# A change to a kernel

A Trainium2 kernel in raw Bass. Each change is traced through the code before it is run; then its result is given, and at the end why.

## The inputs

The reference program's inputs, by name, type and shape:

~~~text
x: float32 [4, 256, 256]
ctx_512: float32 [4, 256, 64]
L0_attn_Wq: float32 [256, 256]
L0_attn_Wk: float32 [256, 256]
L0_attn_Wv: float32 [256, 256]
L0_attn_Wo: float32 [256, 256]
L0_attn_rms_w: float32 [256]
L0_xattn_W_k: float32 [64, 64]
L0_xattn_b_k: float32 [64]
L0_xattn_ln_gamma: float32 [256]
L0_xattn_ln_beta: float32 [256]
L0_ffn_Wr: float32 [256, 8]
L0_ffn_We: float32 [8, 256, 256]
L0_ffn_be: float32 [8, 256]
~~~

## The kernel

This version passes the check below.

~~~python
from contextlib import ExitStack
import numpy as np
import concourse.bass as bass
from concourse import mybir
F32 = mybir.dt.float32
F32R = mybir.dt.float32r
U32 = mybir.dt.uint32
ALU = mybir.AluOpType
ACT = mybir.ActivationFunctionType
AX_X = mybir.AxisListType.X
P = 128
B, T, D = 4, 256, 256
TILES = T // P
KC = D // P
H, DH = 16, 16
GROUPS = H * DH // P
PAIRS = 4
QUADS = H // 4
ROT = DH // 4
DC = 64
E, TOP = 8, 2
UNITS = TILES * E // 2
LN_EPS, RMS_EPS, SIM_EPS = 1e-5, 1e-5, 1e-6
SIM_SCALE = T ** -0.5
FRONT_STEPS, BACK_STEPS = 2, 14
C_IDENT = 0
C_COS = C_IDENT + P
C_SIN = C_COS + TILES * ROT
C_KDEC = C_SIN + TILES * 2 * ROT
C_QDEC = C_KDEC + H
C_PAR = C_QDEC + GROUPS * P
C_BLOCK = C_PAR + 4
C_IOTA = C_BLOCK + P
C_ALL = C_IOTA + E
def shape_constants():
    f = np.float32
    start = 2.0 ** (-2.0 ** (-(np.log2(H) - 3)))
    slopes = np.array([start * start ** i for i in range(H)], f)
    r = np.exp(-slopes.astype(np.float64))
    pos = np.arange(P)
    c = np.zeros((P, C_ALL), f)
    c[:, C_IDENT:C_IDENT + P] = np.eye(P, dtype=f)
    freq = (f(1.0 / 1024.0) ** np.linspace(0.0, 1.0, ROT, dtype=f)).astype(f)
    theta = (np.arange(T, dtype=f)[:, None] * freq[None, :]).astype(f).astype(np.float64)
    cos = np.cos(theta).reshape(TILES, P, ROT).transpose(1, 0, 2)
    sin = np.sin(theta).reshape(TILES, P, ROT).transpose(1, 0, 2)
    c[:, C_COS:C_SIN] = cos.reshape(P, -1)
    c[:, C_SIN:C_KDEC] = np.stack([sin, -sin], axis=2).reshape(P, -1)
    c[:, C_KDEC:C_QDEC] = r[None, :] ** (P - 1.0 - pos[:, None])
    head_of_row = np.arange(P) // DH
    for g in range(GROUPS):
        c[:, C_QDEC + g * P:C_QDEC + (g + 1) * P] = r[g * 8 + head_of_row][:, None] ** (pos[None, :] + 1.0)
    c[:, C_PAR:C_BLOCK] = (head_of_row[:, None] % 4) == np.arange(4)[None, :]
    c[:, C_BLOCK:C_IOTA] = head_of_row[:, None] == head_of_row[None, :]
    c[:, C_IOTA:] = np.arange(E)[None, :]
    diff = pos[None, :] - pos[:, None]
    decay = np.where(diff[:, None, :] >= 0, r[None, :, None] ** np.maximum(diff, 0)[:, None, :], 0.0)
    return c, decay.astype(f).reshape(P, H * P)
class Count:
    def __init__(self, each):
        self.each, self.n, self.i = each, 0, 0
    def begin(self, i):
        self.i, self.n = i, 0
    def tick(self):
        self.n += 1
        return 1
    def now(self):
        return self.i * self.each + self.n
def decoder_layer(nc, x, ctx, wq, wk, wv, wo, rms_w, w_k, b_k, ln_gamma, ln_beta, wr, we, be,
                  consts, decay, out):
    with ExitStack() as stack:
        def sb(name, shape, dt=F32):
            return stack.enter_context(nc.sbuf_tensor(name, shape, dt))
        def sem(name):
            return stack.enter_context(nc.semaphore(name))
        cst = sb("cst", [P, C_ALL])
        dec = sb("dec", [P, H, P])
        w_qkv = sb("w_qkv", [P, KC, 3 * D])
        w_qkv_s = [sb(f"w_qkv_{n}", [P, KC, 3 * D], F32R) for n in ("hi", "lo")]
        w_o = sb("w_o", [P, KC, D])
        rms_col = sb("rms_col", [P, KC])
        w_ctx = sb("w_ctx", [DC, DC])
        w_ctxT = sb("w_ctxT", [DC, DC])
        b_ctx = sb("b_ctx", [DC, 1])
        gam = sb("gam", [P, T])
        bet = sb("bet", [P, T])
        w_r = sb("w_r", [P, KC, E])
        w_r_s = [sb(f"w_r_{n}", [P, KC, E], F32R) for n in ("hi", "lo")]
        w_e = sb("w_e", [P, KC, E * D])
        w_e_s = [sb(f"w_e_{n}", [P, KC, E * D], F32R) for n in ("hi", "lo")]
        b_e = sb("b_e", [E, D])
        nhalf = sb("nhalf", [P, 2])
        onescol = sb("onescol", [P, 1])
        ident = cst[:, C_IDENT:C_IDENT + P]
        xin = sb("xin", [P, TILES, D])
        xres = sb("xres", [P, TILES, D])
        cin = sb("cin", [P, TILES, DC])
        ctxT = sb("ctxT", [DC, T])
        kvT = sb("kvT", [DC, T])
        kv = sb("kv", [P, TILES, DC])
        stats = [sb(f"stats{n}", [P, TILES, 6]) for n in range(4)]
        mv = [sb(f"mv{n}", [P, TILES, 2]) for n in range(4)]
        ve = [sb(f"ve{n}", [P, TILES]) for n in range(4)]
        rs = [sb(f"rs{n}", [P, TILES]) for n in range(4)]
        norm = [sb(f"norm{n}", [P, TILES, D]) for n in range(3)]
        h1T = [sb(f"h1T_{n}", [P, KC, T], F32R) for n in ("hi", "lo")]
        qk = sb("qk", [P, TILES, 2 * D])
        rot_a = sb("rot_a", [P, TILES, 2 * H, 2, ROT])
        rot_b = sb("rot_b", [P, TILES, 2 * H, 2, ROT])
        vpad = sb("vpad", [P, TILES, H, 2 * DH])
        qx = sb("qx", [P, TILES, GROUPS, 4, P])
        kT = sb("kT", [P, TILES, GROUPS, P])
        kd = sb("kd", [P, D])
        qd = sb("qd", [P, GROUPS, P])
        state = sb("state", [P, GROUPS, P])
        probs = sb("probs", [P, TILES, H, P])
        attT = sb("attT", [P, TILES, GROUPS, P])
        sqT = sb("sqT", [P, TILES, GROUPS, P])
        rms_ve = sb("rms_ve", [P, TILES])
        rms_rs = sb("rms_rs", [P, TILES])
        x1 = sb("x1", [P, TILES, D])
        pT = sb("pT", [P, KC, T])
        pkvT = sb("pkvT", [DC, T])
        sim_b = sb("sim_b", [P, TILES])
        z = sb("z", [P, TILES, T])
        zg = sb("zg", [P, TILES, T])
        zb = sb("zb", [P, TILES, T])
        zmax = sb("zmax", [P, TILES])
        nmax = sb("nmax", [P, TILES])
        ez = sb("ez", [P, TILES, T])
        esum = sb("esum", [P, TILES])
        rsum = sb("rsum", [P, TILES])
        x2 = sb("x2", [P, TILES, D])
        h3T = [sb(f"h3T_{n}", [P, KC, T], F32R) for n in ("hi", "lo")]
        lg = sb("lg", [P, TILES, E])
        top = sb("top", [P, TILES, 8])
        idx = sb("idx", [P, TILES, 8], U32)
        idxf = sb("idxf", [P, TILES, TOP])
        onehot = sb("onehot", [P, TOP, TILES, E])
        gdiff = sb("gdiff", [P, TILES])
        gexp = sb("gexp", [P, TILES])
        gden = sb("gden", [P, TILES])
        gw = sb("gw", [P, TOP, TILES])
        gpart = sb("gpart", [P, TOP, TILES, E])
        gate = sb("gate", [P, TILES, E])
        gateT = sb("gateT", [E, T])
        acc = sb("acc", [P, TILES, D])
        outb = sb("outb", [P, TILES, D])
        bank = [stack.enter_context(nc.psum_tensor(f"bank{n}", [P, 512], F32)) for n in range(6)]
        ebank = [stack.enter_context(nc.psum_tensor(f"ebank{n}", [P, 512], F32)) for n in range(2)]
        s_x, s_ctx = sem("x_loaded"), sem("ctx_loaded")
        s_cst, s_dec, s_wqkv, s_wo, s_wx, s_gb, s_wr, s_be = (
            sem(f"{n}_loaded") for n in ("consts", "decay", "wqkv", "wo", "wctx", "gamma_beta", "wr", "be"))
        s_we = [sem(f"we{k}_loaded") for k in range(KC)]
        s_const = sem("pool_consts_ready")
        s_hi, s_lo = sem("weights_high_parts"), sem("weights_low_parts")
        s_wqkv_hi, s_wqkv_lo = sem("wqkv_high_parts"), sem("wqkv_low_parts")
        v_front, v_back = sem("vector_front_step"), sem("vector_back_step")
        s_wo_scaled = sem("wo_scaled")
        s_wctxT_ps, s_wctxT = sem("wctxT_in_psum"), sem("wctxT_ready")
        s_var = [sem(f"ln{n}_variance") for n in (1, 2, 3)]
        s_rstd = [sem(f"ln{n}_rstd") for n in (1, 2, 3)]
        s_norm = [sem(f"ln{n}_normalized") for n in (1, 2, 3)]
        s_nT_ps = [sem(f"ln{n}_transposed") for n in (1, 2, 3)]
        s_nT = [sem(f"ln{n}_T_on_sbuf") for n in (1, 2, 3)]
        s_nT_lo = [sem(f"ln{n}_T_low_part") for n in (1, 2, 3)]
        s_xres = sem("residual_copied")
        s_qkv_ps, s_qk, s_v = sem("qkv_in_psum"), sem("qk_on_sbuf"), sem("v_on_sbuf")
        s_rb, s_rot, s_kd = sem("rotary_cross_terms"), sem("rotated"), sem("k_decayed")
        s_qkT_ps, s_qkT, s_qd = sem("qkT_in_psum"), sem("qkT_on_sbuf"), sem("q_decayed")
        s_st_ps, s_st = sem("state_in_psum"), sem("state_masked")
        s_sc_ps, s_sc = sem("scores_in_psum"), sem("scores_decayed")
        s_at_ps, s_at = sem("attention_in_psum"), sem("attention_on_sbuf")
        s_ss, s_y = sem("square_sums"), sem("attention_projected")
        s_rms_var, s_rms_rstd, s_x1 = sem("rms_variance"), sem("rms_rstd"), sem("x1_ready")
        s_c_ps, s_c = sem("context_step_in_psum"), sem("context_step_on_sbuf")
        s_pk_ps, s_pk = sem("pkv_in_psum"), sem("pkv_on_sbuf")
        s_sim = sem("similarity_in_psum")
        s_sv, s_sr, s_sb = sem("sim_variance"), sem("sim_rstd"), sem("sim_shift")
        s_z, s_nm, s_ez, s_x2 = (sem("sim_normalized"), sem("sim_negmax"), sem("sim_exp"), sem("x2_ready"))
        s_lg, s_gd, s_ge, s_gate = sem("logits"), sem("gate_difference"), sem("gate_exp"), sem("gates_ready")
        s_gT_ps, s_gT, s_gb_ps, s_acc = (sem("gatesT_in_psum"), sem("gatesT_on_sbuf"),
                                         sem("expert_bias_in_psum"), sem("accumulator_ready"))
        s_ex, s_exd = sem("expert_pair_in_psum"), sem("expert_products_added")
        s_st0, s_st1 = sem("tile0_stored"), sem("tile1_stored")
        block = stack.enter_context(nc.Block())
        def passes(eng, body):
            body(0, True, False, False)
            body(1, True, True, False)
            with eng.Fori(2, B) as i:
                body(i, True, True, True)
            body(B, False, True, True)
            body(B + 1, False, False, True)
        @block.sync
        def _(sp):
            def load_x(i):
                sp.dma_start(xin[:], x[i].rearrange("(t p) d -> p t d", p=P)).then_inc(s_x, 16)
            load_x(0)
            for n, w in enumerate((wq, wk, wv)):
                sp.dma_start(w_qkv[:, :, n * D:(n + 1) * D], w.rearrange("(c p) n -> p c n", p=P)).then_inc(s_wqkv, 16)
            sp.dma_start(dec[:], decay.rearrange("p (h n) -> p h n", h=H)).then_inc(s_dec, 16)
            for c in range(KC):
                sp.dma_start(w_e[:, c].rearrange("p (e f) -> p e f", e=E),
                             we.rearrange("e (c p) f -> p c e f", p=P)[:, c]).then_inc(s_we[c], 16)
            def body(i, front, back, rest):
                if front and back:
                    sp.wait_ge(s_norm[0], TILES * i)
                    sp.wait_ge(s_xres, i)
                    load_x(i)
                    sp.wait_ge(s_c_ps, 3 * (i - 1) + 1)
                    sp.dma_start(cin[:], ctx[i].rearrange("(t p) d -> p t d", p=P)).then_inc(s_ctx, 16)
                for t, done in ((0, s_st0), (1, s_st1)):
                    if rest:
                        b = i - 2
                        sp.wait_ge(s_exd, E * (TILES * b + t + 1))
                        sp.dma_start(out[b].rearrange("(t p) d -> p t d", p=P)[:, t, :], outb[:, t, :]).then_inc(done, 16)
            passes(sp, body)
            sp.wait_ge(s_st0, 16 * B)
            sp.wait_ge(s_st1, 16 * B)
        @block.gpsimd
        def _(pool):
            nc.gpsimd.memset(nhalf[:], -0.5).then_inc(s_const, 1)
            nc.gpsimd.memset(onescol[:], 1.0).then_inc(s_const, 1)
            nc.gpsimd.memset(vpad[:], 0.0).then_inc(s_const, 1)
            pool.wait_ge(s_const, 3)
            def rsqrt(dst, src, i, ready, done, each=1):
                pool.wait_ge(ready, each * (i + 1))
                nc.gpsimd.tensor_tensor(dst[:], src[:], nhalf[:], ALU.pow).then_inc(done, 1)
            def body(i, front, back, rest):
                if front:
                    rsqrt(rs[0], ve[0], i, s_var[0], s_rstd[0])
                if back:
                    rsqrt(rs[3], ve[3], i - 1, s_sv, s_sr)
                for t in range(TILES if front else 0):
                    pool.wait_ge(s_qk, TILES * i + t + 1)
                    v = qk[:, t, :].rearrange("p (h a r) -> p h a r", a=2, r=DH // 2)
                    for a in range(2):
                        at = C_SIN + (t * 2 + a) * ROT
                        sin = cst[:, at:at + ROT].unsqueeze(1).to_broadcast([P, 2 * H, ROT])
                        nc.gpsimd.tensor_tensor(rot_b[:, t, :, a, :], v[:, :, 1 - a, 0:ROT], sin,
                                                ALU.mult).then_inc(s_rb, 1)
                if front:
                    pool.wait_ge(s_rot, TILES * i + 1)
                    kdec = cst[:, C_KDEC:C_KDEC + H].unsqueeze(2).to_broadcast([P, H, DH])
                    nc.gpsimd.tensor_tensor(kd[:].rearrange("p (h d) -> p h d", h=H),
                                            qk[:, 0, D:].rearrange("p (h d) -> p h d", h=H), kdec,
                                            ALU.mult).then_inc(s_kd, 1)
                if back:
                    rsqrt(rs[2], ve[2], i - 1, s_var[2], s_rstd[2])
                if front and not back:
                    for c in range(KC):
                        pool.wait_ge(s_hi, 1 + c + 1)
                        nc.gpsimd.tensor_tensor(w_e_s[1][:, c], w_e[:, c], w_e_s[0][:, c].bitcast(F32),
                                                ALU.subtract).then_inc(s_lo, 1)
                if front:
                    rsqrt(rms_rs, rms_ve, i, s_rms_var, s_rms_rstd, TILES)
                    rsqrt(rs[1], ve[1], i, s_var[1], s_rstd[1])
            passes(pool, body)
        @block.scalar
        def _(act):
            act.dma_start(cst[:], consts).then_inc(s_cst, 16)
            act.dma_start(cin[:], ctx[0].rearrange("(t p) d -> p t d", p=P)).then_inc(s_ctx, 16)
            act.dma_start(w_ctx[:], w_k).then_inc(s_wx, 16)
            act.dma_start(b_ctx[:], b_k.rearrange("(p a) -> p a", a=1)).then_inc(s_wx, 16)
            act.dma_start(w_o[:], wo.rearrange("(c p) n -> p c n", p=P)).then_inc(s_wo, 16)
            for c in range(KC):
                act.dma_start(rms_col[:, c:c + 1], rms_w[c * P:(c + 1) * P].rearrange("(p a) -> p a", a=1)).then_inc(s_wo, 16)
            act.dma_start(gam[:], ln_gamma.partition_broadcast(P)).then_inc(s_gb, 16)
            act.dma_start(bet[:], ln_beta.partition_broadcast(P)).then_inc(s_gb, 16)
            act.dma_start(w_r[:], wr.rearrange("(c p) e -> p c e", p=P)).then_inc(s_wr, 16)
            act.dma_start(b_e[:], be).then_inc(s_be, 16)
            act.wait_ge(s_wqkv, 48)
            act.copy(w_qkv_s[0][:], w_qkv[:]).then_inc(s_wqkv_hi, 1)
            act.wait_ge(s_wctxT_ps, 1)
            act.copy(w_ctxT[:], bank[5][0:DC, 0:DC]).then_inc(s_wctxT, 1)
            act.wait_ge(s_cst, 16)
            act.wait_ge(s_wx, 32)
            act.wait_ge(s_const, 3)
            def body(i, front, back, rest):
                j = i - 1
                def transposed(n, b, banks, dst):
                    for t in range(TILES):
                        act.wait_ge(s_nT_ps[n], TILES * b + t + 1)
                        act.copy(dst[:, :, t * P:(t + 1) * P],
                                 banks[t][:, 0:D].rearrange("p (c n) -> p c n", c=KC)).then_inc(s_nT[n], 1)
                def values_queries_keys(t):
                    act.wait_ge(s_qkv_ps, TILES * i + t + 1)
                    act.copy(qk[:, t, :], bank[t][:]).then_inc(s_qk, 1)
                    vp = vpad[:, t].rearrange("p (k a) n -> p k (a n)", a=2)
                    for a in range(2):
                        o = nc.scalar.copy(vp[:, :, a * 48:a * 48 + DH],
                                           bank[2 + t][:, 0:D].rearrange("p (k a n) -> p k a n", a=2, n=DH)[:, :, a, :])
                    o.then_inc(s_v, 1)
                def softmax_exp(t):
                    act.wait_ge(s_nm, TILES * j + t + 1)
                    act.activation(ez[:, t], zb[:, t], ACT.Exp, bias=nmax[:, t:t + 1],
                                   accum_out=esum[:, t:t + 1]).then_inc(s_ez, 1)
                def head_queries(t):
                    act.wait_ge(s_qkT_ps, TILES * i + t + 1)
                    act.copy(kT[:, t], bank[t][:, D:].rearrange("p (g n) -> p g n", g=GROUPS))
                    for k in range(4):
                        o = act.activation(qx[:, t, :, k, :], bank[t][:, 0:D].rearrange("p (g n) -> p g n", g=GROUPS),
                                           ACT.Copy, scale=cst[:, C_PAR + k:C_PAR + k + 1])
                    o.then_inc(s_qkT, 1)
                if back:
                    transposed(1, j, bank[4:6], pT)
                if front:
                    transposed(0, i, bank[0:2], h1T[0])
                if back:
                    for t in range(TILES):
                        act.wait_ge(s_pk_ps, TILES * j + t + 1)
                        act.activation(pkvT[:, t * P:(t + 1) * P], bank[2 + t][0:DC, 0:P], ACT.Copy,
                                       scale=SIM_SCALE).then_inc(s_pk, 1)
                if front:
                    act.wait_ge(s_c_ps, 3 * i + 1)
                    act.copy(ctxT[:], bank[5][0:DC, 0:T]).then_inc(s_c, 1)
                    act.wait_ge(s_x, 16 * (i + 1))
                    if back:
                        act.wait_ge(s_x1, TILES * i)
                    act.copy(xres[:], xin[:]).then_inc(s_xres, 1)
                if back:
                    act.wait_ge(s_sb, i)
                    for t in range(TILES):
                        act.activation(z[:, t], bank[4][:, t * T:(t + 1) * T], ACT.Identity, bias=sim_b[:, t:t + 1],
                                       scale=rs[3][:, t:t + 1]).then_inc(s_z, 1)
                if front:
                    values_queries_keys(0)
                    act.wait_ge(s_c_ps, 3 * i + 2)
                    act.activation(kvT[:], bank[5][0:DC, 0:T], ACT.Identity, bias=b_ctx[:]).then_inc(s_c, 1)
                for t in range(TILES if back else 0):
                    softmax_exp(t)
                if front:
                    values_queries_keys(1)
                    act.wait_ge(s_c_ps, 3 * i + 3)
                    act.copy(kv[:], bank[5][:, 0:TILES * DC].rearrange("p (t d) -> p t d", t=TILES)).then_inc(s_c, 1)
                    head_queries(0)
                if back:
                    transposed(2, j, ebank, h3T[0])
                if front:
                    head_queries(1)
                if front and not back:
                    act.wait_ge(s_wr, 16)
                    act.copy(w_r_s[0][:], w_r[:]).then_inc(s_hi, 1)
                    for c in range(KC):
                        act.wait_ge(s_we[c], 16)
                        act.copy(w_e_s[0][:, c], w_e[:, c]).then_inc(s_hi, 1)
                if back:
                    act.wait_ge(s_gd, i)
                    act.activation(gexp[:], gdiff[:], ACT.Exp).then_inc(s_ge, 1)
                    act.wait_ge(s_gT_ps, i)
                    act.copy(gateT[:], ebank[1][0:E, 0:T]).then_inc(s_gT, 1)
                for t in range(TILES if front else 0):
                    act.wait_ge(s_at_ps, TILES * i + t + 1)
                    src = bank[t][:, 0:D].rearrange("p (g n) -> p g n", g=GROUPS)
                    act.activation(sqT[:, t], src, ACT.Square)
                    act.copy(attT[:, t], src).then_inc(s_at, 1)
            passes(act, body)
        @block.vector
        def _(dve):
            vf, vb = Count(FRONT_STEPS), Count(BACK_STEPS)
            def ln_stats(n, src, ready):
                for t in range(TILES):
                    nc.vector.bn_stats(stats[n][:, t, :], src(t))
                dve.drain()
                for t in range(TILES):
                    nc.vector.bn_aggr(mv[n][:, t, :], stats[n][:, t, :])
                dve.drain()
                nc.vector.tensor_scalar(ve[n][:], mv[n][:, :, 1], SIM_EPS if n == 3 else LN_EPS, None,
                                        ALU.add).then_inc(ready, 1)
            def ln_apply(n, src, b):
                dve.wait_ge(s_rstd[n], b + 1)
                for t in range(TILES):
                    nc.vector.tensor_scalar(norm[n][:, t, :], src[:, t, :], mv[n][:, t, 0:1], rs[n][:, t:t + 1],
                                            ALU.subtract, ALU.mult).then_inc(s_norm[n], 1)
            def low_parts(n, b, banks, dst):
                for t in range(TILES):
                    dve.wait_ge(s_nT[n], TILES * b + t + 1)
                    cols = slice(t * P, (t + 1) * P)
                    nc.vector.tensor_tensor(dst[1][:, :, cols], banks[t][:, 0:D].rearrange("p (c n) -> p c n", c=KC),
                                            dst[0][:, :, cols].bitcast(F32), ALU.subtract).then_inc(s_nT_lo[n], 1)
            def add_experts(b, u):
                t, q = divmod(u, E // 2)
                dve.wait_ge(s_ex, UNITS * b + u + 1)
                for k in range(2):
                    e = 2 * q + k
                    last = e == E - 1
                    if last and not (isinstance(b, int) and b == 0):
                        dve.wait_ge(s_st0 if t == 0 else s_st1, 16 * b)
                    nc.vector.scalar_tensor_tensor(
                        out=outb[:, t, :] if last else acc[:, t, :], in0=ebank[q % 2][:, k * D:(k + 1) * D],
                        scalar=gate[:, t, e:e + 1], in1=acc[:, t, :], op0=ALU.mult,
                        op1=ALU.add).then_inc(s_exd, 1)
                    if not last:
                        dve.wait_ge(s_exd, E * TILES * b + 2 * u + k + 1)
            def body(i, front, back, rest):
                j = i - 1
                vf.begin(i)
                vb.begin(j)
                def rotate(t):
                    dve.wait_ge(s_qk, TILES * i + t + 1)
                    rows = qk[:, t, :].rearrange("p (h r) -> p h r", r=DH // 2)[:, :, 0:ROT]
                    cos = cst[:, C_COS + t * ROT:C_COS + (t + 1) * ROT].unsqueeze(1).to_broadcast([P, 4 * H, ROT])
                    ra = rot_a[:, t].rearrange("p h a r -> p (h a) r")
                    rb = rot_b[:, t].rearrange("p h a r -> p (h a) r")
                    nc.vector.tensor_tensor(ra, rows, cos, ALU.mult).then_inc(v_front, vf.tick())
                    dve.wait_ge(v_front, vf.now())
                    dve.wait_ge(s_rb, 2 * (TILES * i + t + 1))
                    nc.vector.tensor_tensor(rows, ra, rb, ALU.add).then_inc(s_rot, 1)
                def softmax_input(t):
                    dve.wait_ge(s_z, TILES * j + t + 1)
                    nc.vector.tensor_tensor(zg[:, t], z[:, t], gam[:], ALU.mult)
                    dve.drain()
                    nc.vector.tensor_tensor_reduce(out=zb[:, t], in0=zg[:, t], in1=bet[:], scale=1.0,
                                                   scalar=-3.0e38, op0=ALU.add, op1=ALU.max,
                                                   accum_out=zmax[:, t:t + 1]).then_inc(v_back, vb.tick())
                    dve.wait_ge(v_back, vb.now())
                    nc.vector.tensor_scalar(nmax[:, t:t + 1], zmax[:, t:t + 1], -1.0, None,
                                            ALU.mult).then_inc(s_nm, 1)
                def residual2(t):
                    dve.wait_ge(s_ez, TILES * j + t + 1)
                    nc.vector.reciprocal(rsum[:, t:t + 1], esum[:, t:t + 1]).then_inc(v_back, vb.tick())
                    dve.wait_ge(v_back, vb.now())
                    nc.vector.scalar_tensor_tensor(out=x2[:, t, :], in0=ez[:, t], scalar=rsum[:, t:t + 1],
                                                   in1=x1[:, t, :], op0=ALU.mult, op1=ALU.add).then_inc(s_x2, 1)
                def decay_scores(t):
                    for n in range(QUADS):
                        dve.wait_ge(s_sc_ps, QUADS * (TILES * i + t) + n + 1)
                        nc.vector.tensor_tensor(probs[:, t, 4 * n:4 * n + 4, :],
                                                bank[2 + n][:].rearrange("p (h n) -> p h n", h=4),
                                                dec[:, 4 * n:4 * n + 4, :], ALU.mult).then_inc(s_sc, 1)
                def route():
                    dve.wait_ge(s_lg, i)
                    nc.vector.tensor_copy(lg[:], ebank[0][:, 0:TILES * E].rearrange("p (t e) -> p t e", e=E))
                    dve.drain()
                    for t in range(TILES):
                        nc.vector.max(top[:, t, :], lg[:, t, :]).then_inc(v_back, vb.tick())
                    dve.wait_ge(v_back, vb.now())
                    nc.vector.tensor_tensor(gdiff[:], top[:, :, 1], top[:, :, 0], ALU.subtract).then_inc(s_gd, 1)
                    for t in range(TILES):
                        nc.vector.max_index(idx[:, t, :], top[:, t, :], lg[:, t, :]).then_inc(v_back, vb.tick())
                    dve.wait_ge(v_back, vb.now())
                    nc.vector.tensor_copy(idxf[:], idx[:, :, 0:TOP]).then_inc(v_back, vb.tick())
                    dve.wait_ge(v_back, vb.now())
                    iota = cst[:, C_IOTA:C_IOTA + E].unsqueeze(1).to_broadcast([P, TILES, E])
                    for k in range(TOP):
                        nc.vector.tensor_tensor(onehot[:, k], iota, idxf[:, :, k:k + 1].to_broadcast([P, TILES, E]),
                                                ALU.is_equal)
                    dve.wait_ge(s_ge, i)
                    nc.vector.tensor_scalar(gden[:], gexp[:], 1.0, None, ALU.add).then_inc(v_back, vb.tick())
                    dve.wait_ge(v_back, vb.now())
                    nc.vector.reciprocal(gw[:, 0, :], gden[:]).then_inc(v_back, vb.tick())
                    dve.wait_ge(v_back, vb.now())
                    nc.vector.tensor_tensor(gw[:, 1, :], gexp[:], gw[:, 0, :], ALU.mult).then_inc(v_back, vb.tick())
                    dve.wait_ge(v_back, vb.now())
                    for k in range(TOP):
                        nc.vector.tensor_tensor(gpart[:, k], onehot[:, k],
                                                gw[:, k, :].unsqueeze(2).to_broadcast([P, TILES, E]),
                                                ALU.mult).then_inc(v_back, vb.tick())
                    dve.wait_ge(v_back, vb.now())
                    nc.vector.tensor_tensor(gate[:], gpart[:, 0], gpart[:, 1], ALU.add).then_inc(s_gate, 1)
                def late(u):
                    if rest:
                        add_experts(i - 2, u)
                def soon(u):
                    if back:
                        add_experts(j, u)
                if front:
                    dve.wait_ge(s_x, 16 * (i + 1))
                    ln_stats(0, lambda t: xin[:, t, :], s_var[0])
                late(4)
                if front:
                    ln_apply(0, xin, i)
                if front and not back:
                    dve.wait_ge(s_wqkv_hi, 1)
                    nc.vector.tensor_tensor(w_qkv_s[1][:], w_qkv[:], w_qkv_s[0][:].bitcast(F32),
                                            ALU.subtract).then_inc(s_wqkv_lo, 1)
                    dve.wait_ge(s_cst, 16)
                late(5)
                if front:
                    low_parts(0, i, bank[0:2], h1T)
                if back:
                    dve.wait_ge(s_sim, i)
                    ln_stats(3, lambda t: bank[4][:, t * T:(t + 1) * T], s_sv)
                late(6)
                if back:
                    dve.wait_ge(s_sr, i)
                    nc.vector.scalar_tensor_tensor(out=sim_b[:], in0=mv[3][:, :, 0], scalar=-1.0, in1=rs[3][:],
                                                   op0=ALU.mult, op1=ALU.mult).then_inc(s_sb, 1)
                if front and not back:
                    dve.wait_ge(s_wo, 16 * (1 + KC))
                    for c in range(KC):
                        nc.vector.tensor_scalar(w_o[:, c, :], w_o[:, c, :], rms_col[:, c:c + 1], None,
                                                ALU.mult).then_inc(s_wo_scaled, 1)
                    dve.wait_ge(s_gb, 32)
                if back:
                    softmax_input(0)
                    softmax_input(1)
                if front:
                    rotate(0)
                if back:
                    residual2(0)
                    residual2(1)
                    dve.wait_ge(s_x2, TILES * i)
                    ln_stats(2, lambda t: x2[:, t, :], s_var[2])
                if front:
                    rotate(1)
                late(7)
                if back:
                    ln_apply(2, x2, j)
                if front:
                    if not back:
                        dve.wait_ge(s_dec, 16)
                if back:
                    low_parts(2, j, ebank, h3T)
                if front:
                    decay_scores(0)
                    dve.wait_ge(s_qkT, TILES * i + 2)
                    if back:
                        dve.wait_ge(s_at_ps, TILES * i)
                    nc.vector.tensor_tensor(qd[:], bank[1][:, 0:D].rearrange("p (g n) -> p g n", g=GROUPS),
                                            cst[:, C_QDEC:C_QDEC + D].rearrange("p (g n) -> p g n", g=GROUPS),
                                            ALU.mult).then_inc(s_qd, 1)
                    dve.wait_ge(s_st_ps, i + 1)
                    nc.vector.tensor_tensor(state[:], bank[0][:, 0:D].rearrange("p (g n) -> p g n", g=GROUPS),
                                            cst[:, C_BLOCK:C_BLOCK + P].unsqueeze(1).to_broadcast([P, GROUPS, P]),
                                            ALU.mult).then_inc(s_st, 1)
                if back:
                    route()
                if front and not back:
                    dve.wait_ge(s_hi, 1)
                    nc.vector.tensor_tensor(w_r_s[1][:], w_r[:], w_r_s[0][:].bitcast(F32), ALU.subtract).then_inc(s_lo, 1)
                if front:
                    decay_scores(1)
                if back:
                    dve.wait_ge(s_gb_ps, i)
                    nc.vector.tensor_tensor(acc[:], x2[:], ebank[0][:].rearrange("p (t n) -> p t n", t=TILES),
                                            ALU.add).then_inc(s_acc, 1)
                    dve.wait_ge(s_acc, i)
                soon(0)
                if front:
                    for t in range(TILES):
                        dve.wait_ge(s_ss, TILES * i + t + 1)
                        nc.vector.tensor_scalar(rms_ve[:, t:t + 1], bank[4 + t][:, 0:1], 1.0 / D, RMS_EPS,
                                                ALU.mult, ALU.add).then_inc(s_rms_var, 1)
                    dve.wait_ge(s_rms_rstd, i + 1)
                    dve.wait_ge(s_xres, i + 1)
                    for t in range(TILES):
                        dve.wait_ge(s_y, TILES * i + t + 1)
                        nc.vector.scalar_tensor_tensor(out=x1[:, t, :], in0=bank[2 + t][:, 0:D],
                                                       scalar=rms_rs[:, t:t + 1], in1=xres[:, t, :],
                                                       op0=ALU.mult, op1=ALU.add).then_inc(s_x1, 1)
                    dve.wait_ge(s_x1, TILES * i + 2)
                    ln_stats(1, lambda t: x1[:, t, :], s_var[1])
                soon(1)
                if front:
                    ln_apply(1, x1, i)
                soon(2)
                soon(3)
                if not front and not back:
                    return
                assert (not front or vf.n == vf.each) and (not back or vb.n == vb.each), (vf.n, vb.n)
            passes(dve, body)
        @block.tensor
        def _(pe):
            pe.wait_ge(s_cst, 16)
            pe.wait_ge(s_wx, 32)
            pe.transpose(bank[5][0:DC, 0:DC], w_ctx[:], ident[0:DC, 0:DC]).then_inc(s_wctxT_ps, 1)
            pe.wait_ge(s_wctxT, 1)
            def split_product(dst, a, b, a_cols, b_cols):
                parts = [(0, 0), (1, 0), (0, 1)]
                for n, (ka, kb) in enumerate(parts):
                    for c in range(KC):
                        mm = pe.matmul(dst, a[ka][:, c, a_cols], b[kb][:, c, b_cols],
                                       start=(n == 0 and c == 0), stop=(n == 2 and c == KC - 1))
                return mm
            def transposes(n, b, banks):
                for t in range(TILES):
                    pe.wait_ge(s_norm[n], TILES * b + t + 1)
                    for c in range(KC):
                        mm = pe.transpose(banks[t][:, c * P:(c + 1) * P], norm[n][:, t, c * P:(c + 1) * P], ident)
                    mm.then_inc(s_nT_ps[n], 1)
            def body(i, front, back, rest):
                j = i - 1
                first = isinstance(i, int) and i == 0
                def expert_unit(there, b, u):
                    if not there:
                        return
                    t, q = divmod(u, E // 2)
                    if u == 0:
                        pe.wait_ge(s_acc, b + 1)
                    elif u >= 2:
                        pe.wait_ge(s_exd, 2 * (UNITS * b + u - 1))
                    split_product(ebank[q % 2][:], h3T, w_e_s, slice(t * P, (t + 1) * P),
                                  slice(2 * q * D, 2 * (q + 1) * D)).then_inc(s_ex, 1)
                def qkv(t):
                    pe.wait_ge(s_nT_lo[0], TILES * i + t + 1)
                    cols = slice(t * P, (t + 1) * P)
                    split_product(bank[t][:], h1T, w_qkv_s, cols, slice(0, 2 * D))
                    pe.wait_ge(s_c, 3 * i + 1 + t)
                    split_product(bank[2 + t][:, 0:D], h1T, w_qkv_s, cols, slice(2 * D, 3 * D)).then_inc(s_qkv_ps, 1)
                def scores(t):
                    pe.wait_ge(s_qkT, TILES * i + t + 1)
                    for g in range(GROUPS):
                        for half in range(2):
                            n = 2 * g + half
                            if t > 0:
                                pe.wait_ge(s_sc, QUADS * (TILES * i + t - 1) + n + 1)
                            rows = slice(64 * half, 64 * half + 64)
                            pe.matmul(bank[2 + n][:], kT[rows, t, g, :], qx[rows, t, g, :, :],
                                      start=True, stop=True).then_inc(s_sc_ps, 1)
                def attend(t):
                    if t == 0:
                        pe.wait_ge(s_st, i + 1)
                    else:
                        pe.wait_ge(s_qd, i + 1)
                    for g in range(GROUPS):
                        for par in range(2):
                            for q in range(PAIRS):
                                h = g * 8 + q * 2 + par
                                if h % 4 == 0:
                                    pe.wait_ge(s_sc, QUADS * (TILES * i + t) + h // 4 + 1)
                                mm = pe.matmul(bank[t][32 * q:32 * q + 32, g * P:(g + 1) * P], vpad[:, t, h, :],
                                               probs[:, t, h, :],
                                               start=(par == 0), stop=(par == 1 and t == 0))
                        if t == 1:
                            for q in range(PAIRS):
                                mm = pe.matmul(bank[t][32 * q:32 * q + 32, g * P:(g + 1) * P],
                                               state[:, g, 32 * q:32 * q + 32], qd[:, g, :], start=False, stop=True)
                    mm.then_inc(s_at_ps, 1)
                def project(t):
                    pe.wait_ge(s_at, TILES * i + t + 1)
                    for g in range(GROUPS):
                        mm = pe.matmul(bank[4 + t][:, 0:1], sqT[:, t, g, :], onescol[:],
                                       start=(g == 0), stop=(g == GROUPS - 1))
                    mm.then_inc(s_ss, 1)
                    for g in range(GROUPS):
                        mm = pe.matmul(bank[2 + t][:, 0:D], attT[:, t, g, :], w_o[:, g, :],
                                       start=(g == 0), stop=(g == GROUPS - 1))
                    mm.then_inc(s_y, 1)
                def late(u):
                    expert_unit(rest, i - 2, u)
                def soon(u):
                    expert_unit(back, j, u)
                late(4)
                late(5)
                if back:
                    transposes(1, j, bank[4:6])
                if front:
                    pe.wait_ge(s_ctx, 16 * (i + 1))
                    transposes(0, i, bank[0:2])
                if back:
                    pe.wait_ge(s_c, 3 * i)
                    for t in range(TILES):
                        pe.wait_ge(s_nT[1], TILES * j + t + 1)
                        for c in range(TILES):
                            mm = pe.matmul(bank[2 + t][0:DC, 0:P], kv[:, c, :], pT[:, c, t * P:(t + 1) * P],
                                           start=(c == 0), stop=(c == TILES - 1))
                        mm.then_inc(s_pk_ps, 1)
                if front:
                    for t in range(TILES):
                        mm = pe.transpose(bank[5][0:DC, t * P:(t + 1) * P], cin[:, t, :], ident)
                    mm.then_inc(s_c_ps, 1)
                if back:
                    for t in range(TILES):
                        pe.wait_ge(s_pk, TILES * j + t + 1)
                        mm = pe.matmul(bank[4][:, t * T:(t + 1) * T], pkvT[:, t * P:(t + 1) * P], kvT[:], start=True, stop=True)
                    mm.then_inc(s_sim, 1)
                late(6)
                if front:
                    if first:
                        pe.wait_ge(s_wqkv_lo, 1)
                    qkv(0)
                    pe.matmul(bank[5][0:DC, 0:T], w_ctxT[:], ctxT[:], start=True, stop=True).then_inc(s_c_ps, 1)
                    qkv(1)
                    for t in range(TILES):
                        mm = pe.transpose(bank[5][:, t * DC:(t + 1) * DC], kvT[:, t * P:(t + 1) * P], ident[0:DC, 0:DC])
                    mm.then_inc(s_c_ps, 1)
                    for t in range(TILES):
                        pe.wait_ge(s_rot, TILES * i + t + 1)
                        for b in range(2 * GROUPS):
                            mm = pe.transpose(bank[t][:, b * P:(b + 1) * P], qk[:, t, b * P:(b + 1) * P], ident)
                        mm.then_inc(s_qkT_ps, 1)
                        if t == 0:
                            late(7)
                else:
                    late(7)
                if back:
                    if rest:
                        pe.wait_ge(s_exd, 2 * UNITS * j)
                    transposes(2, j, ebank)
                if front:
                    pe.wait_ge(s_c, 3 * i + 3)
                    scores(0)
                if back:
                    pe.wait_ge(s_lo, 1 + KC)
                    for t in range(TILES):
                        pe.wait_ge(s_nT_lo[2], TILES * j + t + 1)
                        mm = split_product(ebank[0][:, t * E:(t + 1) * E], h3T, w_r_s, slice(t * P, (t + 1) * P), slice(0, E))
                    mm.then_inc(s_lg, 1)
                if front:
                    pe.wait_ge(s_kd, i + 1)
                    for g in range(GROUPS):
                        vg = vpad[:, 0].rearrange("p (k a) n -> p k (a n)", a=2)[:, g * PAIRS:(g + 1) * PAIRS]
                        vg = vg.rearrange("p k (u n) -> p k u n", n=DH)[:, :, 0:4:3, :]
                        mm = pe.matmul(bank[0][:, g * P:(g + 1) * P], kd[:, g * P:(g + 1) * P], vg,
                                       start=True, stop=True)
                    mm.then_inc(s_st_ps, 1)
                    scores(1)
                    attend(0)
                if back:
                    pe.wait_ge(s_be, 16)
                    pe.wait_ge(s_gate, i)
                    for t in range(TILES):
                        mm = pe.transpose(ebank[1][0:E, t * P:(t + 1) * P], gate[:, t, :], ident)
                    mm.then_inc(s_gT_ps, 1)
                if front:
                    attend(1)
                if back:
                    pe.wait_ge(s_gT, i)
                    for t in range(TILES):
                        mm = pe.matmul(ebank[0][:, t * D:(t + 1) * D], gateT[:, t * P:(t + 1) * P], b_e[:],
                                       start=True, stop=True)
                    mm.then_inc(s_gb_ps, 1)
                if front:
                    pe.wait_ge(s_wo_scaled, KC)
                    project(0)
                soon(0)
                if front:
                    project(1)
                soon(1)
                soon(2)
                soon(3)
            passes(pe, body)
_INS = ["x", "ctx_512", "L0_attn_Wq", "L0_attn_Wk", "L0_attn_Wv", "L0_attn_Wo", "L0_attn_rms_w",
        "L0_xattn_W_k", "L0_xattn_b_k", "L0_xattn_ln_gamma", "L0_xattn_ln_beta",
        "L0_ffn_Wr", "L0_ffn_We", "L0_ffn_be"]
def kernel(**inputs):
    import concourse.bacc as _bacc
    from concourse.bass_utils import run_bass_kernel_spmd as _run
    nc = _bacc.Bacc("TRN2", target_bir_lowering=False, num_devices=1)
    arrays, args = {}, []
    small, decay = shape_constants()
    named = [(name, inputs[name]) for name in _INS] + [("consts", small), ("decay", decay)]
    for name, value in named:
        a = np.ascontiguousarray(value)
        arrays[f"in_{name}"] = a
        args.append(nc.dram_tensor(f"in_{name}", a.shape, mybir.dt.from_np(a.dtype), kind="ExternalInput").ap())
    args.append(nc.dram_tensor("out_0", (B, T, D), F32, kind="ExternalOutput").ap())
    decoder_layer(nc, *args)
    r = _run(nc, [arrays], core_ids=[0])
    return r.results[0]["out_0"]
~~~

## The check

Each version is built for the chip and then run in the instruction-level simulator with its race detector on. The run must end, and the outputs must be finite and agree with the reference within bounds. A version can fail by a data race, a semaphore race, a deadlock, NaN or inf, wrong values, a read of memory that it has not written, or a refusal by the build. The simulator fills memory that was never written with NaN and refuses most reads of bytes that still belong to an earlier tile.

## Change 1, to the kernel above

~~~diff
--- before.py
+++ after.py
@@ -333,11 +333,8 @@
                     values_queries_keys(1)
                     act.wait_ge(s_c_ps, 3 * i + 3)
                     act.copy(kv[:], bank[5][:, 0:TILES * DC].rearrange("p (t d) -> p t d", t=TILES)).then_inc(s_c, 1)
-                    head_queries(0)
-                if back:
-                    transposed(2, j, ebank, h3T[0])
-                if front:
-                    head_queries(1)
+                    for t in range(TILES):
+                        head_queries(t)
                 if front and not back:
                     act.wait_ge(s_wr, 16)
                     act.copy(w_r_s[0][:], w_r[:]).then_inc(s_hi, 1)
@@ -345,6 +342,7 @@
                         act.wait_ge(s_we[c], 16)
                         act.copy(w_e_s[0][:, c], w_e[:, c]).then_inc(s_hi, 1)
                 if back:
+                    transposed(2, j, ebank, h3T[0])
                     act.wait_ge(s_gd, i)
                     act.activation(gexp[:], gdiff[:], ACT.Exp).then_inc(s_ge, 1)
                     act.wait_ge(s_gT_ps, i)
@@ -467,7 +465,7 @@
                 if front:
                     dve.wait_ge(s_x, 16 * (i + 1))
                     ln_stats(0, lambda t: xin[:, t, :], s_var[0])
-                late(4)
+                late(3)
                 if front:
                     ln_apply(0, xin, i)
                 if front and not back:
@@ -475,6 +473,7 @@
                     nc.vector.tensor_tensor(w_qkv_s[1][:], w_qkv[:], w_qkv_s[0][:].bitcast(F32),
                                             ALU.subtract).then_inc(s_wqkv_lo, 1)
                     dve.wait_ge(s_cst, 16)
+                late(4)
                 late(5)
                 if front:
                     low_parts(0, i, bank[0:2], h1T)
@@ -500,19 +499,17 @@
                 if back:
                     residual2(0)
                     residual2(1)
+                if front:
+                    rotate(1)
+                if back:
                     dve.wait_ge(s_x2, TILES * i)
                     ln_stats(2, lambda t: x2[:, t, :], s_var[2])
-                if front:
-                    rotate(1)
                 late(7)
                 if back:
                     ln_apply(2, x2, j)
                 if front:
                     if not back:
                         dve.wait_ge(s_dec, 16)
-                if back:
-                    low_parts(2, j, ebank, h3T)
-                if front:
                     decay_scores(0)
                     dve.wait_ge(s_qkT, TILES * i + 2)
                     if back:
@@ -520,28 +517,31 @@
                     nc.vector.tensor_tensor(qd[:], bank[1][:, 0:D].rearrange("p (g n) -> p g n", g=GROUPS),
                                             cst[:, C_QDEC:C_QDEC + D].rearrange("p (g n) -> p g n", g=GROUPS),
                                             ALU.mult).then_inc(s_qd, 1)
+                if back:
+                    low_parts(2, j, ebank, h3T)
+                if front:
                     dve.wait_ge(s_st_ps, i + 1)
                     nc.vector.tensor_tensor(state[:], bank[0][:, 0:D].rearrange("p (g n) -> p g n", g=GROUPS),
                                             cst[:, C_BLOCK:C_BLOCK + P].unsqueeze(1).to_broadcast([P, GROUPS, P]),
                                             ALU.mult).then_inc(s_st, 1)
-                if back:
-                    route()
                 if front and not back:
                     dve.wait_ge(s_hi, 1)
                     nc.vector.tensor_tensor(w_r_s[1][:], w_r[:], w_r_s[0][:].bitcast(F32), ALU.subtract).then_inc(s_lo, 1)
                 if front:
                     decay_scores(1)
+                if back:
+                    route()
+                if front:
+                    for t in range(TILES):
+                        dve.wait_ge(s_ss, TILES * i + t + 1)
+                        nc.vector.tensor_scalar(rms_ve[:, t:t + 1], bank[4 + t][:, 0:1], 1.0 / D, RMS_EPS,
+                                                ALU.mult, ALU.add).then_inc(s_rms_var, 1)
                 if back:
                     dve.wait_ge(s_gb_ps, i)
                     nc.vector.tensor_tensor(acc[:], x2[:], ebank[0][:].rearrange("p (t n) -> p t n", t=TILES),
                                             ALU.add).then_inc(s_acc, 1)
                     dve.wait_ge(s_acc, i)
-                soon(0)
-                if front:
-                    for t in range(TILES):
-                        dve.wait_ge(s_ss, TILES * i + t + 1)
-                        nc.vector.tensor_scalar(rms_ve[:, t:t + 1], bank[4 + t][:, 0:1], 1.0 / D, RMS_EPS,
-                                                ALU.mult, ALU.add).then_inc(s_rms_var, 1)
+                if front:
                     dve.wait_ge(s_rms_rstd, i + 1)
                     dve.wait_ge(s_xres, i + 1)
                     for t in range(TILES):
@@ -549,13 +549,14 @@
                         nc.vector.scalar_tensor_tensor(out=x1[:, t, :], in0=bank[2 + t][:, 0:D],
                                                        scalar=rms_rs[:, t:t + 1], in1=xres[:, t, :],
                                                        op0=ALU.mult, op1=ALU.add).then_inc(s_x1, 1)
+                soon(0)
+                if front:
                     dve.wait_ge(s_x1, TILES * i + 2)
                     ln_stats(1, lambda t: x1[:, t, :], s_var[1])
                 soon(1)
+                soon(2)
                 if front:
                     ln_apply(1, x1, i)
-                soon(2)
-                soon(3)
                 if not front and not back:
                     return
                 assert (not front or vf.n == vf.each) and (not back or vb.n == vb.each), (vf.n, vb.n)
@@ -608,6 +609,14 @@
                             rows = slice(64 * half, 64 * half + 64)
                             pe.matmul(bank[2 + n][:], kT[rows, t, g, :], qx[rows, t, g, :, :],
                                       start=True, stop=True).then_inc(s_sc_ps, 1)
+                def state_product():
+                    pe.wait_ge(s_kd, i + 1)
+                    for g in range(GROUPS):
+                        vg = vpad[:, 0].rearrange("p (k a) n -> p k (a n)", a=2)[:, g * PAIRS:(g + 1) * PAIRS]
+                        vg = vg.rearrange("p k (u n) -> p k u n", n=DH)[:, :, 0:4:3, :]
+                        mm = pe.matmul(bank[0][:, g * P:(g + 1) * P], kd[:, g * P:(g + 1) * P], vg,
+                                       start=True, stop=True)
+                    mm.then_inc(s_st_ps, 1)
                 def attend(t):
                     if t == 0:
                         pe.wait_ge(s_st, i + 1)
@@ -641,10 +650,11 @@
                     expert_unit(rest, i - 2, u)
                 def soon(u):
                     expert_unit(back, j, u)
+                late(3)
                 late(4)
+                if back:
+                    transposes(1, j, bank[4:6])
                 late(5)
-                if back:
-                    transposes(1, j, bank[4:6])
                 if front:
                     pe.wait_ge(s_ctx, 16 * (i + 1))
                     transposes(0, i, bank[0:2])
@@ -684,13 +694,17 @@
                             late(7)
                 else:
                     late(7)
+                if front:
+                    pe.wait_ge(s_c, 3 * i + 3)
+                    scores(0)
                 if back:
                     if rest:
                         pe.wait_ge(s_exd, 2 * UNITS * j)
                     transposes(2, j, ebank)
                 if front:
-                    pe.wait_ge(s_c, 3 * i + 3)
-                    scores(0)
+                    state_product()
+                if front:
+                    scores(1)
                 if back:
                     pe.wait_ge(s_lo, 1 + KC)
                     for t in range(TILES):
@@ -698,15 +712,10 @@
                         mm = split_product(ebank[0][:, t * E:(t + 1) * E], h3T, w_r_s, slice(t * P, (t + 1) * P), slice(0, E))
                     mm.then_inc(s_lg, 1)
                 if front:
-                    pe.wait_ge(s_kd, i + 1)
-                    for g in range(GROUPS):
-                        vg = vpad[:, 0].rearrange("p (k a) n -> p k (a n)", a=2)[:, g * PAIRS:(g + 1) * PAIRS]
-                        vg = vg.rearrange("p k (u n) -> p k u n", n=DH)[:, :, 0:4:3, :]
-                        mm = pe.matmul(bank[0][:, g * P:(g + 1) * P], kd[:, g * P:(g + 1) * P], vg,
-                                       start=True, stop=True)
-                    mm.then_inc(s_st_ps, 1)
-                    scores(1)
                     attend(0)
+                    attend(1)
+                    pe.wait_ge(s_wo_scaled, KC)
+                    project(0)
                 if back:
                     pe.wait_ge(s_be, 16)
                     pe.wait_ge(s_gate, i)
@@ -714,22 +723,16 @@
                         mm = pe.transpose(ebank[1][0:E, t * P:(t + 1) * P], gate[:, t, :], ident)
                     mm.then_inc(s_gT_ps, 1)
                 if front:
-                    attend(1)
+                    project(1)
                 if back:
                     pe.wait_ge(s_gT, i)
                     for t in range(TILES):
                         mm = pe.matmul(ebank[0][:, t * D:(t + 1) * D], gateT[:, t * P:(t + 1) * P], b_e[:],
                                        start=True, stop=True)
                     mm.then_inc(s_gb_ps, 1)
-                if front:
-                    pe.wait_ge(s_wo_scaled, KC)
-                    project(0)
                 soon(0)
-                if front:
-                    project(1)
                 soon(1)
                 soon(2)
-                soon(3)
             passes(pe, body)
 _INS = ["x", "ctx_512", "L0_attn_Wq", "L0_attn_Wk", "L0_attn_Wv", "L0_attn_Wo", "L0_attn_rms_w",
         "L0_xattn_W_k", "L0_xattn_b_k", "L0_xattn_ln_gamma", "L0_xattn_ln_beta",
~~~

### Trace

**1. Hunks, in order.**
- ACT: `head_queries(0)` and `(1)` become adjacent. `transposed(2, j, ebank, h3T[0])` moves to the head of the `s_gd`/`s_gT_ps` block.
- DVE: `late(3)` comes after `ln_stats(0)`, and `late(4)` after `ln_apply(0)`.
- DVE: `rotate(1)` precedes `ln_stats(2)`. `low_parts(2)` follows `qd`. `route()` follows `decay_scores(1)`. The rms variance step precedes `acc`. x1 precedes `soon(0)`. `soon(3)` is gone.
- PE: `state_product` is factored out (bank[0], `s_kd`, `s_st_ps`). `late(3)` is added and `late(5)` follows `transposes(1)`.
- PE: `scores(0)` precedes `transposes(2)`, and `state_product` and `scores(1)` precede the logits. `attend(0)`, `attend(1)` and `project(0)` precede the gate transposes. `project(1)` precedes the bias product. `soon(3)` is gone.

**2. Does unit 3 stay in sequence?** Both engines now run units 0..2 of batch b in body b+1 and units 3..7 in body b+2. For b=0, PE `late(3)` waits `s_exd` >= 2*(0+3-1) = 4, which is units 0 and 1. DVE unit 3 waits `s_ex` >= 4, then its self-waits are 2*3+0+1 = 7 and none for the last expert. PE `late(5)` waits 8, given by DVE `late(3)`, which precedes `ln_apply(0)`. The store of tile 0 waits `s_exd` >= 8. `gate` and `acc` are rewritten only later in the same body, by `route()` and the `acc` add. The sequence agrees.

**3. Can h3T or ebank be overwritten under units 3..7?** PE reaches `transposes(2, j, ebank)` only past `pe.wait_ge(s_exd, 2 * UNITS * j)`. For j=1 that is 16, all of batch 0. ACT rewrites `h3T[0]` only after `s_nT_ps[2]`, carried by those transposes. Since the Trainium skill states that matmuls complete in program order, the units reading `h3T` are over. No overlap.

**4. Is the earlier `state_product` safe on bank[0]?** ACT reads bank[0] in `head_queries(0)`, whose last activation increments `s_qkT`. `scores(0)` waits `s_qkT` >= 2i+1 ahead of it on PE. DVE takes `qd` from bank[1], and `attend(1)` waits `s_qd`. The writer of bank[0] at `attend(0)` waits `s_st`. `scores(1)` waits `s_sc` quad by quad, so banks 2..5 have been read. Closed.

**5. Does the middle of body 1 advance?** DVE does `rotate(0)`, both `residual2`, then `rotate(1)`. ACT supplies `s_qk` = 4 after `softmax_exp(1)`, whose `s_nm` DVE has already issued. `ln_apply(2)` lets PE run `transposes(2)` after `scores(0)`. `decay_scores(0)` and `qd` need only `scores(0)` and `s_qkT` = 4. `low_parts(2)` needs ACT `transposed(2)`, which now stands after both head queries. `state` needs `s_st_ps` = 2, and PE issues it after `transposes(2)`. `decay_scores(1)` needs `scores(1)`. Logits follow the low parts, and `route()` gets `s_lg` = 1. There is no cycle so far.

**6. Who releases `project(0)` in body 1?** PE now runs `attend(0)`, `attend(1)`, then `project(0)`, whose first line is `pe.wait_ge(s_at, TILES * i + t + 1)`: `s_at` >= 3 for i=1, t=0. Body 0 leaves `s_at` at 2. The only increment is ACT's `act.copy(attT[:, t], src).then_inc(s_at, 1)`, in the loop at the end of ACT's body.

ACT's order before that loop in body 1 is `transposed(2)`, wait `s_gd`, `gexp`, `act.wait_ge(s_gT_ps, i)`, copy `gateT`. So ACT must see `s_gT_ps` >= 1 before it can raise `s_at` to 3.

**7. Who raises `s_gT_ps`?** Only the PE transposes of `gate` into `ebank[1]`, closed by `mm.then_inc(s_gT_ps, 1)`. The diff now prints these after `project(0)`. Body 0 has `back` False, so `s_gT_ps` is 0 on entry to body 1. PE stops at `s_at` >= 3, and ACT stops at `s_gT_ps` >= 1. Each engine's instruction stream cannot pass its own wait, and no DVE or Pool instruction increments either semaphore. The cycle closes on every schedule.

In the old order the gate transposes stood ahead of `project(0)`, and the ACT tail was not edited to match. DVE finishes `route()` and then stops at `s_ss` >= 3, so it gives no way out.

**8. Does body 0 meet something sooner?** With `back` False the gate block is absent on both engines. PE reaches `project(0)` with ACT free to copy `attT`. `project(0)` writes banks 4 and 2 after `attend(1)` has waited for every `s_sc` of tile 1. Body 0 ends cleanly.

**9. Weighing.** The expert shift, bank[0] and the ebank reuse hold. The certain fault is the PE/ACT cycle in body 1 between `s_at` >= 3 and `s_gT_ps` >= 1, with no race found on the way to it. The forecast is a deadlock.

Verdict before the run: it deadlocks (chance of passing: 2 in 100).

### Result

The version deadlocked.

~~~text
DeadlockException: Deadlock detected!
simulate(): machine quiescent with 31 timeline(s) still parked — deadlock:
  core 0 I-1423: parked on SemWait { wait: SyncWait { sync_type: semaphore, id: 155, ant_name: Some("attention_on_sbuf"), wait_mode: sem_ge_imm, wait_value: Some(3), wait_reg: None }, receive_overhead_ns: 29 }
  core 0 I-165: parked on SemWait { wait: SyncWait { sync_type: semaphore, id: 158, ant_name: Some("rms_variance"), wait_mode: sem_ge_imm, wait_value: Some(4), wait_reg: None }, receive_overhead_ns: 35 }
  core 0 I-1931: parked on SemWait { wait: SyncWait { sync_type: semaphore, id: 182, ant_name: Some("expert_products_added"), wait_mode: sem_ge_reg, wait_value: None, wait_reg: Some("SP_tmp_96") }, receive_overhead_ns: 0 }
  core 0 I-326: parked on SemWait { wait: SyncWait { sync_type: semaphore, id: 177, ant_name: Some("gatesT_in_psum"), wait_mode: sem_ge_imm, wait_value: Some(1), wait_reg: None }, receive_overhead_ns: 8 }
[cut]
~~~

## Trying a fix

Steps 6 and 7 already found it. I-1423 is PE in `project(0)` of body 1, at attention_on_sbuf >= 3; the gatesT_in_psum >= 1 line is ACT's wait. A repair must let ACT copy `attT` before that wait.

~~~diff
--- before.py
+++ after.py
@@ -346,6 +346,4 @@
                     act.wait_ge(s_gd, i)
                     act.activation(gexp[:], gdiff[:], ACT.Exp).then_inc(s_ge, 1)
-                    act.wait_ge(s_gT_ps, i)
-                    act.copy(gateT[:], ebank[1][0:E, 0:T]).then_inc(s_gT, 1)
                 for t in range(TILES if front else 0):
                     act.wait_ge(s_at_ps, TILES * i + t + 1)
@@ -353,4 +351,7 @@
                     act.activation(sqT[:, t], src, ACT.Square)
                     act.copy(attT[:, t], src).then_inc(s_at, 1)
+                if back:
+                    act.wait_ge(s_gT_ps, i)
+                    act.copy(gateT[:], ebank[1][0:E, 0:T]).then_inc(s_gT, 1)
             passes(act, body)
         @block.vector
~~~

PE issues both `attend` calls before any gate transpose, so ACT can finish both `attT` copies and release both projections. `gexp` stays ahead of them, so `route()` still gets `s_ge`. The bias product still waits `s_gT`, which also guards `ebank[1]` and `gateT`. DVE gets both `s_ss` counts before it needs `s_gb_ps`. Semaphore counts are unchanged. The remaining risk is a race in the shifted expert units that the early stop hid; the recount finds none. Chance of passing: 90 in 100.

The patched version passed the check.

The run confirms that no deadlock or race is left in the simulator; the patched version was not run on a chip. The patch cures the fault and keeps the whole change; it gives up only a `gateT` copy ahead of the second `attT` copy. "A repair must let ACT copy `attT` before that wait" is false: putting the gate transposes back ahead of `project(0)` on PE would also break the cycle, but takes back a line of the change.

## Why change 1 failed

The deciding rule is that an engine's stream does not pass its own unmet wait. In the first passing kernel the same ACT lines stood, but PE issued the gate transposes before `attend(1)` and `project(0)`, so `s_gT_ps` rose first.

The Trainium skill's hang guide names unsatisfiable semaphore waits as a cause of hangs, so a chip would hang too (not run).

The trace in hindsight. The forecast was right, and steps 6 and 7 decided it.

Step 5 is false in "`decay_scores(0)` and `qd` need only `scores(0)` and `s_qkT` = 4": in body 1 `qd` also waits `s_at_ps` >= TILES*1 = 2, which body 0's two `attend` calls supply. The conclusion there stands.

The other numbers recount correctly: 4, 7, 8 and 16 for `s_exd`, 4 for `s_ex`. The first result settles that body 1 is reached and that nothing was reported before the deadlock. The patched version keeps the expert shift, the earlier `state_product` and the ebank order, so those closings agree with it in the simulator. The deadlock hid no second fault that the check finds.

To carry over. When blocks are reordered on one engine's in-order stream, check for each wait moved ahead of a producer whether the increment that satisfies that wait depends, directly or through other engines, on the producer now behind it.
